# Routed expert down-projection: W3 and second hidden activations fed to TensorE as plain fp32, W3 ring deepened to four, staging buffers and semaphores removed

A Trainium2 kernel in raw Bass, reviewed for correctness before it was run.

## The reference

~~~python
import numpy as np
import jax
import jax.numpy as jnp
def _softmax(x, axis=-1):
    return jax.nn.softmax(x, axis=axis)
def _gelu(x):
    return jax.nn.gelu(x, approximate=True)
def _silu(x):
    return jax.nn.silu(x)
def _sigmoid(x):
    return jax.nn.sigmoid(x)
def _layernorm(x, axis=-1, eps=1e-05):
    m = jnp.mean(x, axis=axis, keepdims=True)
    v = jnp.var(x, axis=axis, keepdims=True)
    return (x - m) / jnp.sqrt(v + eps)
def _scatter_add(tgt, idx, src, axis=0):
    return tgt.at[idx].add(src)
def _segment_sum(src, seg, n):
    return jax.ops.segment_sum(src, seg, n)
kernel_name = 'mk_gnn_ffn_d1_gnn_r64_75e456'
def setup_inputs(seed: int=0):
    np.random.seed(seed)
    _w = jnp.asarray
    def _rec_inputs():
        import jax
        import jax.numpy as jnp
        _gk = jax.random.key(seed)
        x = -0.0003019 + 1 * jax.random.normal(jax.random.fold_in(_gk, 1), (10000, 1024), jnp.float32)
        src = jax.random.randint(jax.random.fold_in(_gk, 2), (5000,), 0, 10000, jnp.int32)
        dst = jax.random.randint(jax.random.fold_in(_gk, 3), (5000,), 0, 10000, jnp.int32)
        _o = jnp.argsort(dst, stable=True)
        src = src[_o]
        dst = dst[_o]
        return (x, src, dst)
    x, src, dst = _rec_inputs()
    def _L0_gnn_setup():
        import jax, jax.numpy as jnp
        import numpy as np
        N = 20000
        E = 5000
        IN = 1024
        HID = 256
        H = 4
        D = HID // H
        OUT = 1024
        EPS = 1e-06
        NEG_SLOPE = 0.2
        key = jax.random.key(seed)
        ks = jax.random.split(key, 8)
        x = jax.random.normal(ks[0], (N, IN), dtype=jnp.float32)
        edge_index = jax.random.randint(ks[1], (2, E), 0, N, dtype=jnp.int64)
        s = 0.02
        return {'x': x, 'edge_index': edge_index, 'rms_w': jnp.ones((IN,), dtype=jnp.float32), 'W_down': jax.random.normal(ks[2], (IN, HID), dtype=jnp.float32) * s, 'Wl': jax.random.normal(ks[3], (HID, HID), dtype=jnp.float32) * s, 'Wr': jax.random.normal(ks[4], (HID, HID), dtype=jnp.float32) * s, 'att': jax.random.normal(ks[5], (H, D), dtype=jnp.float32) * s, 'W_up': jax.random.normal(ks[6], (HID, OUT), dtype=jnp.float32) * s}
    _L0_gnn_all = _L0_gnn_setup()
    _L0_gnn_in = {k: v for k, v in _L0_gnn_all.items() if k in ('rms_w', 'W_down', 'Wl', 'Wr', 'att', 'W_up')}
    del _L0_gnn_all
    def _L0_ffn_setup():
        import jax, jax.numpy as jnp
        import numpy as np
        D_MODEL = 1024
        D_HIDDEN = 64
        NUM_EXPERT = 8
        TOP_K = 2
        B, N = (1, 128)
        def _expert_mlp(x, W1, b1, W2, b2, W3, b3):
            h = jax.nn.gelu(jnp.einsum('bnd,dh->bnh', x, W1) + b1, approximate=False)
            h = jax.nn.gelu(jnp.einsum('bnh,hk->bnk', h, W2) + b2, approximate=False)
            return jnp.einsum('bnh,hd->bnd', h, W3) + b3
        key = jax.random.key(seed)
        ks = jax.random.split(key, 8)
        s1 = 1.0 / np.sqrt(D_MODEL)
        s2 = 1.0 / np.sqrt(D_HIDDEN)
        return {'x': jax.random.normal(ks[0], (B, N, D_MODEL), jnp.float32), 'expert_tokens': jax.random.normal(ks[1], (NUM_EXPERT, D_MODEL), jnp.float32), 'W1': jax.random.normal(ks[2], (NUM_EXPERT, D_MODEL, D_HIDDEN), jnp.float32) * s1, 'b1': jnp.zeros((NUM_EXPERT, D_HIDDEN), jnp.float32), 'W2': jax.random.normal(ks[3], (NUM_EXPERT, D_HIDDEN, D_HIDDEN), jnp.float32) * s2, 'b2': jnp.zeros((NUM_EXPERT, D_HIDDEN), jnp.float32), 'W3': jax.random.normal(ks[4], (NUM_EXPERT, D_HIDDEN, D_MODEL), jnp.float32) * s2, 'b3': jnp.zeros((NUM_EXPERT, D_MODEL), jnp.float32)}
    _L0_ffn_all = _L0_ffn_setup()
    _L0_ffn_in = {k: v for k, v in _L0_ffn_all.items() if k in ('expert_tokens', 'W1', 'b1', 'W2', 'b2', 'W3', 'b3')}
    del _L0_ffn_all
    return {'x': x, 'src': src, 'dst': dst, 'L0_gnn_rms_w': _L0_gnn_in['rms_w'], 'L0_gnn_W_down': _L0_gnn_in['W_down'], 'L0_gnn_Wl': _L0_gnn_in['Wl'], 'L0_gnn_Wr': _L0_gnn_in['Wr'], 'L0_gnn_att': _L0_gnn_in['att'], 'L0_gnn_W_up': _L0_gnn_in['W_up'], 'L0_ffn_expert_tokens': _L0_ffn_in['expert_tokens'], 'L0_ffn_W1': _L0_ffn_in['W1'], 'L0_ffn_b1': _L0_ffn_in['b1'], 'L0_ffn_W2': _L0_ffn_in['W2'], 'L0_ffn_b2': _L0_ffn_in['b2'], 'L0_ffn_W3': _L0_ffn_in['W3'], 'L0_ffn_b3': _L0_ffn_in['b3']}
def reference(x, src, dst, L0_gnn_rms_w, L0_gnn_W_down, L0_gnn_Wl, L0_gnn_Wr, L0_gnn_att, L0_gnn_W_up, L0_ffn_expert_tokens, L0_ffn_W1, L0_ffn_b1, L0_ffn_W2, L0_ffn_b2, L0_ffn_W3, L0_ffn_b3):
    import jax
    import jax.numpy as jnp
    def _L0_gnn_ref(x, edge_index, rms_w, W_down, Wl, Wr, att, W_up):
        import jax, jax.numpy as jnp
        import numpy as np
        N = 20000
        E = 5000
        IN = 1024
        HID = 256
        H = 4
        D = HID // H
        OUT = 1024
        EPS = 1e-06
        NEG_SLOPE = 0.2
        n = x.shape[0]
        ms = jnp.mean(jnp.square(x), axis=-1, keepdims=True)
        x = x * jax.lax.rsqrt(ms + EPS) * rms_w
        x = x @ W_down
        loop = jnp.arange(n, dtype=edge_index.dtype)
        src = jnp.concatenate([edge_index[0], loop])
        dst = jnp.concatenate([edge_index[1], loop])
        xl = (x @ Wl).reshape(n, H, D)
        xr = (x @ Wr).reshape(n, H, D)
        msg = xl[src] + xr[dst]
        act = jnp.where(msg > 0, msg, NEG_SLOPE * msg)
        e = jnp.einsum('ehd,hd->eh', act, att)
        m = jax.ops.segment_max(e, dst, num_segments=n)
        p = jnp.exp(e - m[dst])
        denom = jax.ops.segment_sum(p, dst, num_segments=n)
        alpha = p / (denom[dst] + 1e-16)
        out = jax.ops.segment_sum(alpha[..., None] * xl[src], dst, num_segments=n)
        out = out.reshape(n, HID)
        return out @ W_up
    def _L0_ffn_ref(x, expert_tokens, W1, b1, W2, b2, W3, b3):
        import jax, jax.numpy as jnp
        import numpy as np
        D_MODEL = 1024
        D_HIDDEN = 64
        NUM_EXPERT = 8
        TOP_K = 2
        B, N = (1, 128)
        def _expert_mlp(x, W1, b1, W2, b2, W3, b3):
            h = jax.nn.gelu(jnp.einsum('bnd,dh->bnh', x, W1) + b1, approximate=False)
            h = jax.nn.gelu(jnp.einsum('bnh,hk->bnk', h, W2) + b2, approximate=False)
            return jnp.einsum('bnh,hd->bnd', h, W3) + b3
        scores = jnp.einsum('bnd,ed->bne', x, expert_tokens)
        _, topk_idx = jax.lax.top_k(scores, TOP_K)
        outputs = jnp.zeros_like(x)
        num_expert = W1.shape[0]
        for i in range(num_expert):
            w = jnp.mean((topk_idx == i).astype(x.dtype), axis=-1, keepdims=True)
            y = _expert_mlp(x, W1[i], b1[i], W2[i], b2[i], W3[i], b3[i])
            outputs = outputs + y * w
        return outputs
    edge_index = jnp.stack([src, dst])
    x = x + _L0_gnn_ref(_layernorm(x, axis=-1), edge_index, L0_gnn_rms_w, L0_gnn_W_down, L0_gnn_Wl, L0_gnn_Wr, L0_gnn_att, L0_gnn_W_up)
    x = x + _L0_ffn_ref(_layernorm(x, axis=-1)[None], L0_ffn_expert_tokens, L0_ffn_W1, L0_ffn_b1, L0_ffn_W2, L0_ffn_b2, L0_ffn_W3, L0_ffn_b3)[0]
    return x
_drawn_inputs = setup_inputs
def setup_inputs(seed=0):
    import zlib
    import numpy as np
    out = dict(_drawn_inputs(seed))
    spreads = {'L0_gnn_rms_w': (1.0, 0.2),
     'L0_ffn_b1': (0.0, 0.277),
     'L0_ffn_b2': (0.0, 0.1),
     'L0_ffn_b3': (0.0, 0.1)}
    factors = {'L0_gnn_Wr': 46.19, 'L0_gnn_att': 35.706}
    for name, (base, spread) in spreads.items():
        noise = np.random.default_rng([zlib.crc32(name.encode()), seed]).standard_normal(out[name].shape)
        drawn = base * np.exp(spread * noise) if base else spread * noise
        out[name] = jnp.asarray(drawn.astype(out[name].dtype))
    for name, factor in factors.items():
        out[name] = (out[name] * factor).astype(out[name].dtype)
    return out
~~~

## The kernel before

This version passed the check below.

Parts that the change does not touch are left out, as marked.

~~~python
from contextlib import ExitStack
import concourse.bass as bass
from concourse import mybir
N, D = 10000, 1024
E = 5000
HID, H = 256, 4
HD = HID // H
NE, EH = 8, 64
P, J = 125, 4
G = P * J
NG = N // G
KD = D // 128
KH = HID // 128
MF = NE * EH // 128
HALF = 512
NC = E // P
CG = 2
NBG = NC // CG
TD = 4
CB = 4
NB = NC // CB
SPLIT = 112
LN_EPS, RMS_EPS = 1e-5, 1e-6
SLOPE = 0.2
TABLE = N + E // 2
CPG = NC // NG
MAPW = 100
HV = HID + H
FAR = -1.0e38
PAIRS = NE * NE
CAP = 10240
TT = 256
NS = TT // 128
NT = (N + NE * (NE - 1) // 2 * (TT - 1)) // TT
NX, NI, AHEAD = 8, 16, 5
NOLD, NR, N3 = 4, 4, 3
ROW = D + 8
SLOTS = NE - 1
LAST_PAIR = (NE - 2) * NE + NE - 1
SENT = 520
F32, F32R, BF16, I32 = mybir.dt.float32, mybir.dt.float32r, mybir.dt.bfloat16, mybir.dt.int32
ALU = mybir.AluOpType
ACT = mybir.ActivationFunctionType
AX = mybir.AxisListType
def wait(engine, sem, value):
# ... lines 46 to 48 left out
def build(nc, x, src, dst, rms_w, w_down, wl, wr, att, w_up, tok, w1, b1, w2, b2, w3, b3, out):
    ctx = ExitStack()
    with ctx:
        origin = (nc.sbuf_base + 31) // 32 * 32
        def put(name, shape, dt, at):
            return nc.alloc_sbuf_tensor_at(name, shape, dt, offset=origin + at)
        def run_of(at, *items):
            made = []
            for name, shape, dt in items:
# ... lines 58 to 63 left out
        def sem(name):
            return ctx.enter_context(nc.semaphore(name))
        psum = ctx.enter_context(nc.psum_tensor("psum", [128, 8 * HALF], F32))
        bank = [psum[:, HALF * i:HALF * (i + 1)] for i in range(8)]
        table = nc.dram_tensor("node_table", [TABLE, 2 * HID], F32)
        where_from = nc.dram_tensor("where_from", [N, 1], I32)
        rows_x1 = nc.dram_tensor("rows_x1", [N, ROW], F32)
        lists = nc.dram_tensor("lists", [(PAIRS + 1) * CAP, 1], I32)
# ... lines 72 to 87 left out
        (dst_col, dst_next_col, src_idx, dst_idx, trash, last_of_chunk, eq_last, earlier,
         pe_pair, pexp, flags, through, chunk_flags, at0) = run_of(
            atb,
            ("dst_col", [P + 1, NC], F32), ("dst_next_col", [P, NC], F32), ("src_idx", [P, NC], I32),
            ("dst_idx", [P, NC], I32), ("trash", [P, 1], F32),
            ("last_of_chunk", [NC, 1], F32), ("eq_last", [P, NC], F32), ("earlier", [NC, NC], F32),
            ("pe_pair", [P, 2, H, NC], F32), ("pexp", [P, 2, H, NC], F32), ("flags", [2 * NC, 2, P], F32),
            ("through", [2 * NC, 2, P], F32), ("chunk_flags", [2 * NC, 2, H], F32))
        (beats, ties, onehot, steps, slot_f, edges_end) = run_of(
            atb,
            ("beats", [P, J, NE, NE], F32), ("ties", [P, J, NE, NE], F32), ("onehot", [P, 2, J, PAIRS], F32R),
            ("steps", [P, J, PAIRS], F32), ("slot_f", [P, J], F32))
        (gl1, h1_hi, h1_lo, gl2, h2_hi, h2_lo, sel_st, routed_end) = run_of(
            0,
            ("gl1", [128, TT], F32), ("h1_hi", [128, TT], F32R), ("h1_lo", [128, TT], F32R),
            ("gl2", [128, TT], F32), ("h2_hi", [128, 2, TT], F32R), ("h2_lo", [128, 2, TT], F32R),
            ("sel_st", [128, 2, 128], F32R))
        xn1, xn_end = run_of(routed_end, ("xn1", [128, D], F32))
        idx_in = put("idx_in", [128, NI, NS], I32, edges_end)
        (ident, b3_hl, sel_t, b1p, b2p, b_raw, tile_tab, at1) = run_of(
            at0,
            ("ident", [128, 128], F32), ("b3_hl", [128, D], F32R), ("sel_t", [128, NE, NE], F32),
            ("b1p", [128, NE, NE], F32), ("b2p", [128, NE, NE], F32), ("b_raw", [128, 2, NE], F32),
            ("tile_tab", [1, 4, NT], I32))
        wup_hi, wup_lo, w1_tab, at2 = run_of(
            at1,
            ("wup_hi", [128, KH, D], F32R), ("wup_lo", [128, KH, D], F32R),
            ("w1_tab", [128, NE, 2, KD, EH], F32R))
        wup_raw = put("wup_raw", [128, KH, D], F32, at1 + KH * D * 4)
        w1_raw = put("w1_raw", [128, NE, 2, KD, EH], F32, at1 + 2 * KH * D * 4)
        xt_hi, xt_lo, _ = run_of(at1, ("xt_hi", [128, KD, TT], F32R), ("xt_lo", [128, KD, TT], F32R))
        w2_tab, at3 = run_of(at2, ("w2_tab", [128, SLOTS, 2 * EH], F32R))
        w2_raw = put("w2_raw", [128, SLOTS, 2 * EH], F32, at2)
# ... lines 121 to 144 left out
        wup_t, b_end = run_of(at5, ("wup_t", [128, KD, HID], F32))
        max_t, seg, tips, tip_row, carried, carried_t, _ = run_of(
            at4, ("max_t", [2 * NC, 2, P], F32), ("seg", [2 * NC, 2, 2, P], F32), ("tips", [2 * NC, 2, 2], F32),
            ("tip_row", [H, 3, 2 * NC], F32), ("carried", [H, 2, 2 * NC + 1], F32), ("carried_t", [2 * NC, 2, H], F32))
        (smat, tot, rden, lsb, carry, _) = run_of(
            at4,
            ("smat", [P + 1, 2, CB, P], F32), ("tot", [P, CB, H], F32),
            ("rden", [P, CB, H], F32), ("lsb", [NC, HV], F32), ("carry", [NC, HV], F32))
        (cx1, cx2, agg, aggt_hi, aggt_lo, c_end) = run_of(
            at3,
            ("cx1", [P, J, ROW], F32), ("cx2", [P, J, ROW], F32), ("agg", [P, 2, J, HID], F32),
            ("aggt_hi", [128, 2, KH, G], F32R), ("aggt_lo", [128, 2, KH, G], F32R))
        at_cx0 = (nc.sbuf_usable_end - origin - J * ROW * 4) // 32 * 32
        cx = [put("cx0", [P, J, ROW], F32, at_cx0), cx1, cx2]
        xb, xn0, w3_raw, st_w1, st_w2, st_w3, r_end = run_of(
            at3,
            ("xb", [128, NX, NS, ROW], F32), ("xn0", [128, D], F32), ("w3_raw", [128, N3, D], F32),
            ("st_w1", [128, 2, 2, KD, 128], F32R), ("st_w2", [128, 2, 2, 128], F32R), ("st_w3", [128, N3, 2, D], F32R))
        tail = put("tail", [128, NOLD * NS * ROW], F32, at3)
        xn = [xn0, xn1]
        assert c_end <= at_cx0 and edges_end + NI * NS * 4 <= at0 and xn_end <= at0, (c_end, at_cx0, edges_end, xn_end, at0)
        assert origin + max(a_end, b_end, r_end) <= nc.sbuf_usable_end, (a_end, b_end, r_end, nc.sbuf_usable_end - origin)
        consts = sem("consts")
        raw_idx, raw_small, raw_wa, raw_wlr, raw_wc = (
            sem("raw_idx"), sem("raw_small"), sem("raw_wa"), sem("raw_wlr"), sem("raw_wc"))
        raw_dst_row, raw_w2 = sem("raw_dst_row"), sem("raw_w2")
        setup_v, setup_t, setup_p = sem("setup_v"), sem("setup_t"), sem("setup_p")
# ... lines 172 to 205 left out
        turns = sem("turns")
        r_col, r_row, r_tab = sem("r_col"), sem("r_row"), sem("r_tab")
        idx_loaded = [sem(f"idx_loaded{b}") for b in range(2)]
        r_clear = sem("r_clear")
        rows_in = [sem(f"rows_in{b}") for b in range(NR)]
        rows_out = [sem(f"rows_out{b}") for b in range(NR)]
        r_xn, r_tp, r_hi, r_lo, r_h1, r_g1, r_h1hi, r_h1lo = (
            sem("r_xn"), sem("r_tp"), sem("r_hi"), sem("r_lo"), sem("r_h1"), sem("r_g1"), sem("r_h1hi"),
            sem("r_h1lo"))
        r_h2, r_g2, r_h2hi, r_h2lo, r_y, r_res = (
            sem("r_h2"), sem("r_g2"), sem("r_h2hi"), sem("r_h2lo"), sem("r_y"), sem("r_res"))
        r_w1, r_w2, r_w3hi, r_w3lo, r_sel = sem("r_w1"), sem("r_w2"), sem("r_w3hi"), sem("r_w3lo"), sem("r_sel")
        w2_up, w3_in = sem("w2_up"), sem("w3_in")
        x_g = x.rearrange("(g p j) d -> g p (j d)", p=P, j=J)
        out_g = out.rearrange("(g p j) d -> g p (j d)", p=P, j=J)
        t_g = table[0:N, :].rearrange("(g p j) d -> g p (j d)", p=P, j=J)
        t_half = table[:, :].rearrange("n (a d) -> (n a) d", a=2)
        t_edge = t_half[2 * N:2 * N + E, :].rearrange("(p c) d -> p c d", p=P)
        T_A, S_A, H_A, X_A = bank[0:3], bank[3], bank[4:6], bank[6:8]
        BANK_A = [0, 1, 2, 0, 1, 2, 0, 1]
        BACK_A = [1, 1, 4, 2, 2, 2, 2, 2]
        UP, T_C, SC, RK = bank[0:4], bank[4:6], bank[6], bank[7]
        T_R, H1, H2, Y = bank[0:2], bank[2], bank[3], bank[4:8]
        ranks = RK[0:P, 0:J * PAIRS].rearrange("p (j b) -> p j b", j=J)
        x1_g = rows_x1[:, :].rearrange("(g p j) d -> g p (j d)", p=P, j=J)
# ... lines 231 to 246 left out
        FILL = 2 * CG * 16
        def wait_gathered(engine, b, t):
            wait(engine, gathered[t], FILL // TD * (b - t) + FILL)
        T_STORED = [32 * (NG // 2), 32 * (NG // 2) + 32]
# ... lines 251 to 262 left out
        def _(sp):
# ... lines 264 to 273 left out
            sp.dma_start(rmsw[:, :], rms_w.rearrange("(k p) -> p k", p=128),
                         allow_slow_non_contiguous=True).then_inc(raw_wa, 16)
            load_x(1, 1)
            sp.dma_start(wlr_raw[:, :, 0:HID], wl.rearrange("(k p) n -> p k n", p=128)).then_inc(raw_wlr, 16)
# ... lines 278 to 280 left out
            for r in (0, NC):
                sp.dma_start(idx_rows[r:r + NC, 1, 0:P], dst.rearrange("(c p) -> c p", p=P)).then_inc(raw_idx, 16)
                sp.dma_start(idx_rows[r + 1:r + NC, 1, P:P + 1],
                             dst[0:(NC - 1) * P].rearrange("(c p) -> c p", p=P)[:, P - 1:P],
                             allow_slow_non_contiguous=True).then_inc(raw_idx, 16)
                sp.dma_start(idx_rows[r:r + NC - 1, 2, 0:P],
                             dst[1:1 + (NC - 1) * P].rearrange("(c p) -> c p", p=P)).then_inc(raw_idx, 16)
# ... lines 288 to 292 left out
            for n, rows in enumerate((b1, b2)):
                for a in range(2):
                    sp.dma_start(b_raw[EH * a:EH * (a + 1), n, :], rows.rearrange("e h -> h e"),
                                 allow_slow_non_contiguous=True).then_inc(raw_small, 16)
            sp.wait_ge(setup_p, 2)
            for n in range((PAIRS + 1) * CAP // (128 * SENT)):
# ... lines 299 to 318 left out
            def load_cx(g):
                for rows in (slice(0, SPLIT), slice(SPLIT, P)):
                    sp.dma_start(cx[g % 3][rows, :, 0:D],
                                 x_g[g, rows, :].rearrange("p (j d) -> p j d", j=J)).then_inc(cx_loaded[g % 3], 16)
            sp.wait_ge(b_lsb, 2)
            sp.dma_start(xls[P:P + 1, :, :], carry[:, :]).then_inc(carry_put, 16)
# ... lines 325 to 354 left out
            def load_list(t):
                off = sp.value_load(tile_tab[0:1, 0, t:t + 1], min_val=0, max_val=(PAIRS + 1) * CAP - TT)
                if t >= NI:
                    sp.wait_ge(rows_out[(t - NI) % NR], 32 * ((t - NI) // NR + 1))
                wait(sp, idx_loaded[t % 2], 16 * (t // 2))
                sp.dma_start(idx_in[:, t % NI, :],
                             lists[bass.ds(off, TT), :].rearrange("(p s) a -> p (s a)", s=NS)
                             ).then_inc(idx_loaded[t % 2], 16)
            def upper_w2(t):
                slot = sp.value_load(tile_tab[0:1, 2, t:t + 1], min_val=0, max_val=SLOTS - 1)
                wait(sp, r_h2, t - 1)
                wait(sp, w2_up, 16 * t)
                sp.dma_start(w2_part(t, 1).bitcast(F32),
                             w2_tab[EH:2 * EH, bass.ds(slot, 1), :].rearrange("p a (v k) -> p (a v) k", v=2).bitcast(F32)
                             ).then_inc(w2_up, 16)
            def load_w3(t):
                for a in range(2):
                    slot = sp.value_load(tile_tab[0:1, 1 + a, t:t + 1], min_val=0, max_val=SLOTS - 1)
                    if a == 0:
                        wait(sp, r_w3lo, t - N3 + 1)
                        wait(sp, w3_in, 32 * t)
                    sp.dma_start(w3_raw[EH * a:EH * (a + 1), t % N3, :],
                                 w3[bass.ds(slot + a, 1), :, :].rearrange("e h n -> (e h) n")).then_inc(w3_in, 16)
            sp.wait_ge(r_tab, 1)
            for par in range(2):
                sp.wait_ge(list_put[par], 16 * J * (NG // 2))
            for t in range(AHEAD):
                load_list(t)
            for b in range(3):
                sp.wait_ge(x1_put[b], 32 * ((NG - b + 2) // 3))
            load_w3(0)
            load_w3(1)
            sp.wait_ge(w2_lo, 1)
            sp.wait_ge(cleared, 3)
            upper_w2(0)
            load_w3(2)
            load_list(AHEAD)
            load_list(AHEAD + 1)
            for t in range(NT):
                if t + 1 < NT:
                    upper_w2(t + 1)
                if t + N3 < NT:
                    load_w3(t + N3)
                if t + AHEAD + 2 < NT:
                    load_list(t + AHEAD + 2)
            for b in range(NR):
                sp.wait_ge(rows_out[b], 32 * ((NT - b + NR - 1) // NR))
        @block.gpsimd
        def _(pool):
            pool.memset(idx_rows[:, :, :], -1)
            pool.memset(tok_st[:, :, :].bitcast(F32), 0.0)
            pool.memset(ident[:, :], 0.0).then_inc(consts, 1)
# ... lines 407 to 510 left out
            def lower_w2_table():
                pool.wait_ge(w2_hi, 1)
                pool.tensor_tensor(w2_tab[:, :, EH:2 * EH], w2_raw[:, :, EH:2 * EH], w2_tab[:, :, 0:EH].bitcast(F32),
                                   ALU.subtract).then_inc(w2_lo, 1)
            pool.wait_ge(map_loaded, 16)
            for par in range(2):
# ... lines 517 to 530 left out
            def clear_rows(t):
                pool.memset(xb[:, t % NX, :, D:D + 2], 0.0).then_inc(r_clear, 1)
            def take_rows(t):
                b = t % NR
                if t >= NX:
                    pool.wait_ge(rows_out[(t - NX) % NR], 32 * ((t - NX) // NR + 1))
                wait(pool, rows_in[b], 32 * (t // NR))
                pool.wait_ge(idx_loaded[t % 2], 16 * (t // 2 + 1))
                if t < NOLD:
                    pool.wait_ge(r_clear, t + 1)
                elif t < NX:
                    pool.wait_ge(cleared, 4)
                else:
                    pool.wait_ge(r_clear, NOLD + t - NX + 1)
                for s in range(NS):
                    pool.indirect_dma_start(
                        out=xb[:, t % NX, s, :], out_offset=None, in_=rows_x1[:, :],
                        in_offset=bass.IndirectOffsetOnAxis(ap=idx_in[:, t % NI, s:s + 1], axis=0),
                        bounds_check=N - 1, oob_is_err=False).then_inc(rows_in[b], 16)
            def lower_w3(t):
                pool.wait_ge(r_w3hi, t + 1)
                pool.tensor_tensor(st_w3[:, t % N3, 1, :], w3_raw[:, t % N3, :], st_w3[:, t % N3, 0, :].bitcast(F32),
                                   ALU.subtract).then_inc(r_w3lo, 1)
            def put_rows(t):
                b = t % NR
                pool.wait_ge(r_res, 4 * (t + 1))
                if t + NX < NT:
                    clear_rows(t + NX)
                wait(pool, rows_out[b], 32 * (t // NR))
                for s in range(NS):
                    pool.indirect_dma_start(
                        out=out[:, :],
                        out_offset=bass.IndirectOffsetOnAxis(ap=idx_in[:, t % NI, s:s + 1], axis=0),
                        in_=xb[:, t % NX, s, 0:D], in_offset=None, bounds_check=N - 1, oob_is_err=False
                    ).then_inc(rows_out[b], 16)
            for b in range(3):
                pool.wait_ge(x1_put[b], 32 * ((NG - b + 2) // 3))
            for t in range(NOLD):
                clear_rows(t)
            take_rows(0)
            take_rows(1)
            lower_w3(0)
            for t in range(2, AHEAD):
                take_rows(t)
            for t in range(NT):
                if t + AHEAD < NT:
                    take_rows(t + AHEAD)
                if t >= 1:
                    lower_w3(t)
                if t >= 1:
                    put_rows(t - 1)
            put_rows(NT - 1)
        @block.scalar
        def _(act):
            def norm(g, par, j):
                act.wait_ge(a_nb, g + 1)
                wait(act, a_tp, KD * (g - 1))
                act.activation(axn[:, par, j, :], ax[:, par, D * j:D * (j + 1)], ACT.Identity,
                               bias=nbias[:, par, j:j + 1], scale=rstd[:, par, j:j + 1]).then_inc(a_xn, 1)
            def high(g, k):
                t = KD * g + k
                act.wait_ge(a_tp, t + 1)
                wait(act, a_mm, t - 3)
                act.activation(axt_hi[:, k % 4, :], T_A[BANK_A[k]][:, 0:G], ACT.Copy).then_inc(a_hi, 1)
            def body(g, par):
                norms = {5: (0,), 6: (1,), 7: (2, 3)} if isinstance(g, int) and g == 0 else {j + 2: (j,) for j in range(J)}
# ... lines 597 to 603 left out
                for m in range(KH):
                    act.wait_ge(a_mm, KD * (g + 1))
                    wait(act, a_lr, J * (g - 1))
                    act.activation(ht_hi[:, par, m, :], H_A[m][:, 0:G], ACT.Copy).then_inc(a_hhi, 1)
                act.wait_ge(a_sc, g + 1)
                wait(act, a_sct, g)
                act.activation(sc_t[:, :], S_A[:, 0:G], ACT.Copy).then_inc(a_scp, 1)
                if has(g, -1):
                    empty_lr(g - 1, 1 - par, 0)
# ... lines 613 to 617 left out
            def empty_lr(g, par, j):
                act.wait_ge(a_lr, J * g + j + 1)
                wait(act, t_stored[par], 16 * (g - par))
                act.activation(trow[:, par, 2 * HID * j:2 * HID * (j + 1)], X_A[0][0:P, :],
                               ACT.Copy).then_inc(a_ev_s, 1)
            def store_table(g, par):
                act.wait_ge(a_ev_s, 2 * (g + 1))
# ... lines 625 to 629 left out
            act.activation(tok_c[:, :, :], tok_t, ACT.Copy)
            act.activation(tok_st[:, :, 0:NE], tok_t, ACT.Copy).then_inc(tok_split, 1)
            for j in range(J):
                norm(0, 0, j)
            high(0, 0)
            high(0, 1)
            act.wait_ge(raw_wlr, 16 * 2)
            act.activation(wlr_hi[:, :, :], wlr_raw[:, :, :], ACT.Copy).then_inc(wlr_split, 1)
            pairs(act, body, 2)
            store_table(NG - 2, 0)
            for half in range(2):
# ... lines 641 to 644 left out
                for rows in (slice(0, SPLIT), slice(SPLIT, P)):
                    act.dma_start(t_g[NG - 1, rows, columns], trow[rows, 1, columns]).then_inc(t_stored[1], 16)
            def split_piece(b):
                if b == WP0:
                    act.wait_ge(raw_wc, 16 * (1 + KD))
                hi, _, raw = weight_piece(b - WP0)
                act.activation(hi, raw, ACT.Copy).then_inc(b_split_s, 1)
            def body_b(b, t):
                if 0 <= b - WP0 < WPIECES:
# ... lines 654 to 659 left out
                wait_gathered(act, b, t)
                act.activation(xld[:, bass.ds(CG * b, CG), :], td[:, t, :, 0:HID], ACT.Copy).then_inc(b_xld, 1)
                act.wait_ge(b_sum, b + 1)
                wait(act, b_red, 2 * (b - 1))
                act.activation(msg[:, t % 2, :, :, :], messages(t % 2), ACT.Copy, scale=SLOPE).then_inc(b_slope, 1)
            batches_of_gathers(act, body_b)
            act.wait_ge(b_max, 5)
# ... lines 667 to 675 left out
            def split_agg(g):
                for m in range(KH):
                    act.wait_ge(c_atp, KH * g + m + 1)
                    wait(act, c_up, 8 * (g - 1))
                    act.activation(aggt_hi[:, g % 2, m, :], T_C[m][:, 0:G], ACT.Copy).then_inc(c_ahi, 1)
            split_agg(0)
            for g in range(NG):
                if g + 1 < NG:
                    split_agg(g + 1)
                if g == S0:
                    act.wait_ge(raw_w2, 16 * 2)
                    act.activation(w2_tab[:, :, 0:EH], w2_raw[:, :, EH:2 * EH], ACT.Copy).then_inc(w2_hi, 1)
            def norm_r(t):
                b = t % NX
                act.wait_ge(rows_in[t % NR], 32 * (t // NR + 1))
                wait(act, r_tp, 4 * t)
                for s in range(NS):
                    act.activation(xn[s][:, :], xb[:, b, s, 0:D], ACT.Identity, bias=xb[:, b, s, D + 1:D + 2],
                                   scale=xb[:, b, s, D:D + 1]).then_inc(r_xn, 1)
            def high_r(t, q):
                act.wait_ge(r_tp, 4 * t + q + 1)
                wait(act, r_h1, 4 * (t - 1) + q + 1)
                act.activation(xt_hi[:, 2 * q:2 * q + 2, :].rearrange("p k n -> p (k n)"), T_R[q % 2], ACT.Copy
                               ).then_inc(r_hi, 1)
            def gelu_1(t, pair):
                act.wait_ge(r_h1, 4 * (t + 1))
                wait(act, r_h1lo, t)
                act.activation(gl1[:, :], H1[:, 0:TT], ACT.Gelu, bias=b1_of(pair)).then_inc(r_g1, 1)
                act.wait_ge(r_g1, t + 1)
                wait(act, r_h2, t)
                act.activation(h1_hi[:, :], gl1[:, :], ACT.Copy).then_inc(r_h1hi, 1)
            def gelu_2(t, pair):
                act.wait_ge(r_h2, t + 1)
                wait(act, r_h2lo, t)
                act.activation(gl2[:, :], H2[:, 0:TT], ACT.Gelu, bias=b2_of(pair)).then_inc(r_g2, 1)
                act.wait_ge(r_g2, t + 1)
                wait(act, r_y, 4 * (t - 1))
                act.activation(h2_hi[:, t % 2, :], gl2[:, :], ACT.Copy).then_inc(r_h2hi, 1)
            def b1_of(pair):
                return b1p[:, :, :].rearrange("p i j -> p (i j)")[:, bass.ds(pair, 1)]
            def b2_of(pair):
                return b2p[:, :, :].rearrange("p i j -> p (i j)")[:, bass.ds(pair, 1)]
            def choose(t, pair):
                wait(act, r_y, 4 * (t - 1))
                act.activation(sel_st[:, t % 2, :],
                               sel_t[:, :, :].rearrange("p i j -> p (i j)")[:, bass.ds(pair, 1)].broadcast_to([128, 128]),
                               ACT.Copy).then_inc(r_sel, 1)
            def pair_of(t):
                return act.value_load(tile_tab[0:1, 3, t:t + 1], min_val=0, max_val=PAIRS - 1)
            def upper_w3(t):
                act.wait_ge(w3_in, 32 * (t + 1))
                wait(act, r_y, 4 * (t - N3 + 1))
                act.activation(st_w3[:, t % N3, 0, :], w3_raw[:, t % N3, :], ACT.Copy).then_inc(r_w3hi, 1)
            act.wait_ge(r_tab, 1)
            for b in range(3):
                act.wait_ge(x1_put[b], 32 * ((NG - b + 2) // 3))
            upper_w3(0)
            norm_r(0)
            high_r(0, 0)
            high_r(0, 1)
            for t in range(NT):
                high_r(t, 2)
                high_r(t, 3)
                if t + 1 < NT:
                    norm_r(t + 1)
                pair = pair_of(t)
                gelu_1(t, pair)
                if t + 1 < NT:
                    high_r(t + 1, 0)
                    high_r(t + 1, 1)
                gelu_2(t, pair)
                choose(t, pair)
                if t + 1 < NT:
                    upper_w3(t + 1)
        @block.vector
        def _(dve):
            def bn(g, par, piece, src_tile, done):
                j, n = piece // 2, piece % 2
                dve.bn_stats(stat[:, j, 6 * n:6 * n + 6],
                             src_tile[:, HALF * n:HALF * (n + 1)]).then_inc(done, 1)
            def moments(g, par, bn_sem, aggr_sem, var_sem, scale, shift):
                dve.wait_ge(bn_sem, 8 * (g + 1))
                dve.sem_inc(turns, 1)
# ... lines 759 to 786 left out
            dve.tensor_tensor(tok_st[:, :, NE:2 * NE], X_A[1][:, 0:KD * NE].rearrange("p (k e) -> p k e", e=NE),
                              tok_st[:, :, 0:NE].bitcast(F32), ALU.subtract).then_inc(tok_split, 1)
            def low(g, k):
                dve.wait_ge(a_hi, KD * g + k + 1)
                dve.tensor_tensor(axt_lo[:, k % 4, :], T_A[BANK_A[k]][:, 0:G], axt_hi[:, k % 4, :].bitcast(F32),
                                  ALU.subtract).then_inc(a_lo, 1)
            dve.wait_ge(raw_wa, 16 * 2)
            for k in range(KD):
# ... lines 795 to 876 left out
            def body(g, par):
# ... lines 878 to 899 left out
                for m in range(KH):
                    dve.wait_ge(a_hhi, KH * g + m + 1)
                    dve.tensor_tensor(ht_lo[:, par, m, :], H_A[m][:, 0:G],
                                      ht_hi[:, par, m, :].bitcast(F32), ALU.subtract).then_inc(a_hlo, 1)
                if has(g, 1):
                    low(g + 1, 0)
# ... lines 906 to 922 left out
            def split_low(b):
                hi, lo, raw = weight_piece(b - WP0)
                dve.wait_ge(b_split_s, b - WP0 + 1)
                if b == WP0:
                    dve.wait_ge(wupt_tp, 4)
                dve.tensor_tensor(lo, raw, hi.bitcast(F32), ALU.subtract).then_inc(w1_split_v, 1)
            def routing_weights():
                dve.wait_ge(m2_mm, 1)
                product = bank[4][:, 0:KH * NE].rearrange("p (m e) -> p m e", m=KH)
                dve.tensor_copy(m2_hi[:, :, :], product).then_inc(m2_split, 1)
                dve.wait_ge(m2_split, 1)
                dve.tensor_tensor(m2_lo[:, :, :], product, m2_hi[:, :, :].bitcast(F32), ALU.subtract
# ... lines 935 to 1005 left out
            for kind in range(2):
                dve.wait_ge(b_back, 2)
                dve.tensor_tensor(pe_pair[:, kind, :, :], pe_pair[:, kind, :, :],
                                  bank[2][0:P, 0:H * NC].rearrange("p (h c) -> p h c", h=H),
                                  ALU.subtract).then_inc(b_max, 1)
            dve.wait_ge(b_exp, 1)
            dve.tensor_copy(xls[0:P, :, HID:HV], pexp[:, 0, :, :].rearrange("p h c -> p c h"))
# ... lines 1013 to 1031 left out
            def finish(b, par):
# ... lines 1033 to 1039 left out
                dve.wait_ge(b_self, b + 1)
                dve.tensor_tensor(rows, sums[:, :, 0:HID], rows, ALU.add).then_inc(b_den, 1)
                dve.wait_ge(b_den, 3 * b + 1)
                dve.reciprocal(rden[:, :, :], tot[:, :, :]).then_inc(b_den, 1)
# ... lines 1044 to 1064 left out
            def low_agg(g, m):
                dve.wait_ge(c_ahi, KH * g + m + 1)
                dve.tensor_tensor(aggt_lo[:, g % 2, m, :], T_C[m][:, 0:G], aggt_hi[:, g % 2, m, :].bitcast(F32),
                                  ALU.subtract).then_inc(c_alo, 1)
            def residual(g, u):
                j, n = u // 2, u % 2
# ... lines 1071 to 1176 left out
            dve.wait_ge(c_rk2, NG)
            dve.tensor_tensor(count, ranks[:, 0, :], bcap[:, :], ALU.subtract).then_inc(r_col, 1)
            dve.wait_ge(r_col, 1)
            dve.tensor_scalar(tiles_of.bitcast(I32), count, float(TT - 1), None, ALU.add).then_inc(r_col, 1)
            dve.wait_ge(r_col, 2)
            dve.tensor_scalar(below.bitcast(I32), tiles_of.bitcast(I32), 8, None, ALU.logical_shift_right
# ... lines 1183 to 1209 left out
            dve.wait_ge(r_row, 1)
            dve.tensor_copy(tile_tab[:, :, :], SC[0:1, 0:4 * 128].rearrange("a (q t) -> a q t", q=4)[:, :, 0:NT]
                            ).then_inc(r_tab, 1)
            def low_r(t, q):
                dve.wait_ge(r_hi, 4 * t + q + 1)
                dve.tensor_tensor(xt_lo[:, 2 * q:2 * q + 2, :].rearrange("p k n -> p (k n)"), T_R[q % 2],
                                  xt_hi[:, 2 * q:2 * q + 2, :].rearrange("p k n -> p (k n)").bitcast(F32),
                                  ALU.subtract).then_inc(r_lo, 1)
            def low_1(t):
                dve.wait_ge(r_h1hi, t + 1)
                wait(dve, r_h2, t)
                dve.tensor_tensor(h1_lo[:, :], gl1[:, :], h1_hi[:, :].bitcast(F32), ALU.subtract).then_inc(r_h1lo, 1)
            def low_2(t):
                dve.wait_ge(r_h2hi, t + 1)
                wait(dve, r_y, 4 * (t - 1))
                dve.tensor_tensor(h2_lo[:, t % 2, :], gl2[:, :], h2_hi[:, t % 2, :].bitcast(F32), ALU.subtract
                                  ).then_inc(r_h2lo, 1)
            def result(t, u):
                s, n = u // 2, u % 2
                dve.wait_ge(r_y, 4 * t + u + 1)
                piece = xb[:, t % NX, s, HALF * n:HALF * (n + 1)]
                dve.scalar_tensor_tensor(piece, Y[u], 0.5, piece, ALU.mult, ALU.add).then_inc(r_res, 1)
            def first_of(t):
                return dve.value_load(tile_tab[0:1, 1, t:t + 1], min_val=0, max_val=SLOTS - 1)
            def second_of(t):
                return dve.value_load(tile_tab[0:1, 2, t:t + 1], min_val=0, max_val=SLOTS - 1)
            def stage_w1(t, a, e):
                wait(dve, r_h1, 4 * (t - 1))
                dve.tensor_copy(
                    st_w1[:, t % 2, :, :, EH * a:EH * (a + 1)].rearrange("p v k h -> p (v k) h"),
                    w1_tab[:, bass.ds(e + a, 1), :, :, :].rearrange("p e v k h -> p (e v k) h")).then_inc(r_w1, 1)
            def lower_w2(t, e):
                wait(dve, r_h2, t - 1)
                dve.tensor_copy(w2_part(t, 0),
                                w2_tab[0:EH, bass.ds(e, 1), :].rearrange("p a (v k) -> p (a v) k", v=2)
                                ).then_inc(r_w2, 1)
            for b in range(3):
                dve.wait_ge(x1_put[b], 32 * ((NG - b + 2) // 3))
            dve.memset(st_w2[:, :, :, :].bitcast(F32), 0.0).then_inc(cleared, 1)
            dve.memset(xb[:, NOLD:NX, :, :], 0.0).then_inc(cleared, 1)
            dve.wait_ge(r_tab, 1)
            e = first_of(0)
# ... lines 1252 to 1258 left out
            for t in range(NT):
# ... lines 1260 to 1265 left out
                    stage_w1(t + 1, 1, second_of(t + 1))
                low_1(t)
                if t >= 1:
                    result(t - 1, 0)
                    result(t - 1, 1)
                if more:
                    lower_w2(t + 1, e)
                    low_r(t + 1, 0)
                    low_r(t + 1, 1)
                low_2(t)
                if t >= 1:
                    result(t - 1, 2)
                    result(t - 1, 3)
            for u in range(4):
                result(NT - 1, u)
        @block.tensor
        def _(pe):
            def product(out_ap, left, right, start, stop):
                pe.matmul(out_ap, left[0], right[0], start=start, stop=False, skip_group_check=True)
                pe.matmul(out_ap, left[0], right[1], start=False, stop=False, skip_group_check=True)
                return pe.matmul(out_ap, left[1], right[0], start=False, stop=stop, skip_group_check=True)
            def small_setup():
                pe.wait_ge(setup_v, 3)
# ... lines 1289 to 1430 left out
            pe.matmul(bank[4][0:NC, 0:HV], earlier[:, :], lsb[:, :], start=True, stop=True,
                      skip_group_check=True).then_inc(b_l, 1)
            def segment_sums(b, par):
                pe.wait_ge(b_sb, b + 1)
# ... lines 1435 to 1526 left out
            def hidden1(t, q):
                pe.wait_ge(r_lo, 4 * t + q + 1)
                if q == 0:
                    pe.wait_ge(r_w1, 2 * (t + 1))
                    wait(pe, r_g1, t)
                for k in (2 * q, 2 * q + 1):
# ... lines 1533 to 1535 left out
            def hidden2(t):
                pe.wait_ge(r_w2, t + 1)
                pe.wait_ge(w2_up, 16 * (t + 1))
                wait(pe, r_g2, t)
                pe.wait_ge(r_h1lo, t + 1)
                weights = st_w2[:, t % 2, 0, :], st_w2[:, t % 2, 1, :]
                product(H2[:, 0:TT], weights, (h1_hi[:, :], h1_lo[:, :]), True, True).then_inc(r_h2, 1)
            def down(t, u):
                s, n = u // 2, u % 2
                if u == 0:
                    pe.wait_ge(r_sel, t + 1)
                    pe.wait_ge(r_w3hi, t + 1)
                    pe.wait_ge(r_w3lo, t + 1)
                    pe.wait_ge(r_h2lo, t + 1)
                wait(pe, r_res, 4 * (t - 1) + u + 1)
                rows = slice(128 * s, 128 * (s + 1))
                pe.matmul(Y[u], sel_st[:, t % 2, :], b3_hl[:, HALF * n:HALF * (n + 1)], start=True, stop=False,
                          skip_group_check=True)
                product(Y[u], (h2_hi[:, t % 2, rows], h2_lo[:, t % 2, rows]),
                        (st_w3[:, t % N3, 0, HALF * n:HALF * (n + 1)], st_w3[:, t % N3, 1, HALF * n:HALF * (n + 1)]),
                        False, True).then_inc(r_y, 1)
            turn_r(0, 0)
            turn_r(0, 1)
            for t in range(NT):
                turn_r(t, 2)
                hidden1(t, 0)
                turn_r(t, 3)
                hidden1(t, 1)
                hidden1(t, 2)
                hidden1(t, 3)
                if t >= 1:
                    down(t - 1, 0)
                    down(t - 1, 1)
                if t + 1 < NT:
                    turn_r(t + 1, 0)
                    turn_r(t + 1, 1)
# ... lines 1572 to 1577 left out
_INS = ["x", "src", "dst", "L0_gnn_rms_w", "L0_gnn_W_down", "L0_gnn_Wl", "L0_gnn_Wr", "L0_gnn_att", "L0_gnn_W_up",
        "L0_ffn_expert_tokens", "L0_ffn_W1", "L0_ffn_b1", "L0_ffn_W2", "L0_ffn_b2", "L0_ffn_W3", "L0_ffn_b3"]
def kernel(**inputs):
# ... lines 1581 to 1585 left out
    for name in _INS:
        a = np.ascontiguousarray(inputs[name])
        arrays[f"in_{name}"] = a
        args.append(nc.dram_tensor(f"in_{name}", a.shape, mybir.dt.from_np(a.dtype), kind="ExternalInput").ap())
    args.append(nc.dram_tensor("out_0", (N, D), F32, kind="ExternalOutput").ap())
# ... lines 1591 to 1594 left out
~~~

## The change

The last expert layer no longer splits its operands into F32R high and low halves. `gelu_2` writes the activations straight into a two-slot fp32 `gl2`, and TensorE multiplies them by the loaded `w3_raw` in one fp32 matmul that accumulates onto the bias matmul. This removes `upper_w3`, `lower_w3`, `low_2`, their tables and four semaphores from ScalarE, GpSimd and VectorE. `w3_raw` becomes a four-slot ring that is released by the matmuls themselves, through `r_y`.

~~~diff
--- before.py
+++ after.py
@@ -32,9 +32,9 @@
 TT = 256
 NS = TT // 128
 NT = (N + NE * (NE - 1) // 2 * (TT - 1)) // TT
 NX, NI, AHEAD = 8, 16, 5
-NOLD, NR, N3 = 4, 4, 3
+NOLD, NR, N3 = 4, 4, 4
 ROW = D + 8
 SLOTS = NE - 1
 LAST_PAIR = (NE - 2) * NE + NE - 1
 SENT = 520
@@ -96,13 +96,12 @@
         (beats, ties, onehot, steps, slot_f, edges_end) = run_of(
             atb,
             ("beats", [P, J, NE, NE], F32), ("ties", [P, J, NE, NE], F32), ("onehot", [P, 2, J, PAIRS], F32R),
             ("steps", [P, J, PAIRS], F32), ("slot_f", [P, J], F32))
-        (gl1, h1_hi, h1_lo, gl2, h2_hi, h2_lo, sel_st, routed_end) = run_of(
+        (gl1, h1_hi, h1_lo, gl2, sel_st, routed_end) = run_of(
             0,
             ("gl1", [128, TT], F32), ("h1_hi", [128, TT], F32R), ("h1_lo", [128, TT], F32R),
-            ("gl2", [128, TT], F32), ("h2_hi", [128, 2, TT], F32R), ("h2_lo", [128, 2, TT], F32R),
-            ("sel_st", [128, 2, 128], F32R))
+            ("gl2", [128, 2, TT], F32), ("sel_st", [128, 2, 128], F32R))
         xn1, xn_end = run_of(routed_end, ("xn1", [128, D], F32))
         idx_in = put("idx_in", [128, NI, NS], I32, edges_end)
         (ident, b3_hl, sel_t, b1p, b2p, b_raw, tile_tab, at1) = run_of(
             at0,
@@ -155,12 +154,12 @@
             ("cx1", [P, J, ROW], F32), ("cx2", [P, J, ROW], F32), ("agg", [P, 2, J, HID], F32),
             ("aggt_hi", [128, 2, KH, G], F32R), ("aggt_lo", [128, 2, KH, G], F32R))
         at_cx0 = (nc.sbuf_usable_end - origin - J * ROW * 4) // 32 * 32
         cx = [put("cx0", [P, J, ROW], F32, at_cx0), cx1, cx2]
-        xb, xn0, w3_raw, st_w1, st_w2, st_w3, r_end = run_of(
+        xb, xn0, w3_raw, st_w1, st_w2, r_end = run_of(
             at3,
             ("xb", [128, NX, NS, ROW], F32), ("xn0", [128, D], F32), ("w3_raw", [128, N3, D], F32),
-            ("st_w1", [128, 2, 2, KD, 128], F32R), ("st_w2", [128, 2, 2, 128], F32R), ("st_w3", [128, N3, 2, D], F32R))
+            ("st_w1", [128, 2, 2, KD, 128], F32R), ("st_w2", [128, 2, 2, 128], F32R))
         tail = put("tail", [128, NOLD * NS * ROW], F32, at3)
         xn = [xn0, xn1]
         assert c_end <= at_cx0 and edges_end + NI * NS * 4 <= at0 and xn_end <= at0, (c_end, at_cx0, edges_end, xn_end, at0)
         assert origin + max(a_end, b_end, r_end) <= nc.sbuf_usable_end, (a_end, b_end, r_end, nc.sbuf_usable_end - origin)
@@ -211,11 +210,10 @@
         rows_out = [sem(f"rows_out{b}") for b in range(NR)]
         r_xn, r_tp, r_hi, r_lo, r_h1, r_g1, r_h1hi, r_h1lo = (
             sem("r_xn"), sem("r_tp"), sem("r_hi"), sem("r_lo"), sem("r_h1"), sem("r_g1"), sem("r_h1hi"),
             sem("r_h1lo"))
-        r_h2, r_g2, r_h2hi, r_h2lo, r_y, r_res = (
-            sem("r_h2"), sem("r_g2"), sem("r_h2hi"), sem("r_h2lo"), sem("r_y"), sem("r_res"))
-        r_w1, r_w2, r_w3hi, r_w3lo, r_sel = sem("r_w1"), sem("r_w2"), sem("r_w3hi"), sem("r_w3lo"), sem("r_sel")
+        r_h2, r_g2, r_y, r_res = sem("r_h2"), sem("r_g2"), sem("r_y"), sem("r_res")
+        r_w1, r_w2, r_sel = sem("r_w1"), sem("r_w2"), sem("r_sel")
         w2_up, w3_in = sem("w2_up"), sem("w3_in")
         x_g = x.rearrange("(g p j) d -> g p (j d)", p=P, j=J)
         out_g = out.rearrange("(g p j) d -> g p (j d)", p=P, j=J)
         t_g = table[0:N, :].rearrange("(g p j) d -> g p (j d)", p=P, j=J)
@@ -370,9 +368,9 @@
             def load_w3(t):
                 for a in range(2):
                     slot = sp.value_load(tile_tab[0:1, 1 + a, t:t + 1], min_val=0, max_val=SLOTS - 1)
                     if a == 0:
-                        wait(sp, r_w3lo, t - N3 + 1)
+                        wait(sp, r_y, 4 * (t - N3 + 1))
                         wait(sp, w3_in, 32 * t)
                     sp.dma_start(w3_raw[EH * a:EH * (a + 1), t % N3, :],
                                  w3[bass.ds(slot + a, 1), :, :].rearrange("e h n -> (e h) n")).then_inc(w3_in, 16)
             sp.wait_ge(r_tab, 1)
@@ -392,10 +390,10 @@
             load_list(AHEAD + 1)
             for t in range(NT):
                 if t + 1 < NT:
                     upper_w2(t + 1)
-                if t + N3 < NT:
-                    load_w3(t + N3)
+                if t + N3 - 1 < NT:
+                    load_w3(t + N3 - 1)
                 if t + AHEAD + 2 < NT:
                     load_list(t + AHEAD + 2)
             for b in range(NR):
                 sp.wait_ge(rows_out[b], 32 * ((NT - b + NR - 1) // NR))
@@ -546,12 +544,8 @@
                     pool.indirect_dma_start(
                         out=xb[:, t % NX, s, :], out_offset=None, in_=rows_x1[:, :],
                         in_offset=bass.IndirectOffsetOnAxis(ap=idx_in[:, t % NI, s:s + 1], axis=0),
                         bounds_check=N - 1, oob_is_err=False).then_inc(rows_in[b], 16)
-            def lower_w3(t):
-                pool.wait_ge(r_w3hi, t + 1)
-                pool.tensor_tensor(st_w3[:, t % N3, 1, :], w3_raw[:, t % N3, :], st_w3[:, t % N3, 0, :].bitcast(F32),
-                                   ALU.subtract).then_inc(r_w3lo, 1)
             def put_rows(t):
                 b = t % NR
                 pool.wait_ge(r_res, 4 * (t + 1))
                 if t + NX < NT:
@@ -568,16 +562,13 @@
             for t in range(NOLD):
                 clear_rows(t)
             take_rows(0)
             take_rows(1)
-            lower_w3(0)
             for t in range(2, AHEAD):
                 take_rows(t)
             for t in range(NT):
                 if t + AHEAD < NT:
                     take_rows(t + AHEAD)
-                if t >= 1:
-                    lower_w3(t)
                 if t >= 1:
                     put_rows(t - 1)
             put_rows(NT - 1)
         @block.scalar
@@ -705,13 +696,10 @@
                 wait(act, r_h2, t)
                 act.activation(h1_hi[:, :], gl1[:, :], ACT.Copy).then_inc(r_h1hi, 1)
             def gelu_2(t, pair):
                 act.wait_ge(r_h2, t + 1)
-                wait(act, r_h2lo, t)
-                act.activation(gl2[:, :], H2[:, 0:TT], ACT.Gelu, bias=b2_of(pair)).then_inc(r_g2, 1)
-                act.wait_ge(r_g2, t + 1)
                 wait(act, r_y, 4 * (t - 1))
-                act.activation(h2_hi[:, t % 2, :], gl2[:, :], ACT.Copy).then_inc(r_h2hi, 1)
+                act.activation(gl2[:, t % 2, :], H2[:, 0:TT], ACT.Gelu, bias=b2_of(pair)).then_inc(r_g2, 1)
             def b1_of(pair):
                 return b1p[:, :, :].rearrange("p i j -> p (i j)")[:, bass.ds(pair, 1)]
             def b2_of(pair):
                 return b2p[:, :, :].rearrange("p i j -> p (i j)")[:, bass.ds(pair, 1)]
@@ -721,16 +709,11 @@
                                sel_t[:, :, :].rearrange("p i j -> p (i j)")[:, bass.ds(pair, 1)].broadcast_to([128, 128]),
                                ACT.Copy).then_inc(r_sel, 1)
             def pair_of(t):
                 return act.value_load(tile_tab[0:1, 3, t:t + 1], min_val=0, max_val=PAIRS - 1)
-            def upper_w3(t):
-                act.wait_ge(w3_in, 32 * (t + 1))
-                wait(act, r_y, 4 * (t - N3 + 1))
-                act.activation(st_w3[:, t % N3, 0, :], w3_raw[:, t % N3, :], ACT.Copy).then_inc(r_w3hi, 1)
             act.wait_ge(r_tab, 1)
             for b in range(3):
                 act.wait_ge(x1_put[b], 32 * ((NG - b + 2) // 3))
-            upper_w3(0)
             norm_r(0)
             high_r(0, 0)
             high_r(0, 1)
             for t in range(NT):
@@ -744,10 +727,8 @@
                     high_r(t + 1, 0)
                     high_r(t + 1, 1)
                 gelu_2(t, pair)
                 choose(t, pair)
-                if t + 1 < NT:
-                    upper_w3(t + 1)
         @block.vector
         def _(dve):
             def bn(g, par, piece, src_tile, done):
                 j, n = piece // 2, piece % 2
@@ -1218,13 +1199,8 @@
             def low_1(t):
                 dve.wait_ge(r_h1hi, t + 1)
                 wait(dve, r_h2, t)
                 dve.tensor_tensor(h1_lo[:, :], gl1[:, :], h1_hi[:, :].bitcast(F32), ALU.subtract).then_inc(r_h1lo, 1)
-            def low_2(t):
-                dve.wait_ge(r_h2hi, t + 1)
-                wait(dve, r_y, 4 * (t - 1))
-                dve.tensor_tensor(h2_lo[:, t % 2, :], gl2[:, :], h2_hi[:, t % 2, :].bitcast(F32), ALU.subtract
-                                  ).then_inc(r_h2lo, 1)
             def result(t, u):
                 s, n = u // 2, u % 2
                 dve.wait_ge(r_y, 4 * t + u + 1)
                 piece = xb[:, t % NX, s, HALF * n:HALF * (n + 1)]
@@ -1271,9 +1247,8 @@
                 if more:
                     lower_w2(t + 1, e)
                     low_r(t + 1, 0)
                     low_r(t + 1, 1)
-                low_2(t)
                 if t >= 1:
                     result(t - 1, 2)
                     result(t - 1, 3)
             for u in range(4):
@@ -1543,18 +1518,16 @@
             def down(t, u):
                 s, n = u // 2, u % 2
                 if u == 0:
                     pe.wait_ge(r_sel, t + 1)
-                    pe.wait_ge(r_w3hi, t + 1)
-                    pe.wait_ge(r_w3lo, t + 1)
-                    pe.wait_ge(r_h2lo, t + 1)
+                    pe.wait_ge(w3_in, 32 * (t + 1))
+                    pe.wait_ge(r_g2, t + 1)
                 wait(pe, r_res, 4 * (t - 1) + u + 1)
                 rows = slice(128 * s, 128 * (s + 1))
                 pe.matmul(Y[u], sel_st[:, t % 2, :], b3_hl[:, HALF * n:HALF * (n + 1)], start=True, stop=False,
                           skip_group_check=True)
-                product(Y[u], (h2_hi[:, t % 2, rows], h2_lo[:, t % 2, rows]),
-                        (st_w3[:, t % N3, 0, HALF * n:HALF * (n + 1)], st_w3[:, t % N3, 1, HALF * n:HALF * (n + 1)]),
-                        False, True).then_inc(r_y, 1)
+                pe.matmul(Y[u], gl2[:, t % 2, rows], w3_raw[:, t % N3, HALF * n:HALF * (n + 1)], start=False, stop=True,
+                          skip_group_check=True).then_inc(r_y, 1)
             turn_r(0, 0)
             turn_r(0, 1)
             for t in range(NT):
                 turn_r(t, 2)
~~~

## The check

The check is the build for the chip, then a run in the instruction-level simulator with its race detector on. The run must end, and the outputs must be finite and agree with the reference within bounds. The ways it can end:

A. it passes
B. a data race: two accesses to the same memory (SBUF, PSUM or DRAM) that nothing orders, a PSUM bank conflict among them
C. a semaphore race: a wait that different increments can meet, or an increment or clear that is not ordered with a wait and can change what the wait sees
D. deadlock or hang: instructions wait on each other for ever, whether the build finds the cycle, the simulator stops, or the run times out
E. NaN or inf turns up in an output or on the way
F. wrong values: finite, but they differ from the reference by more than the check allows
G. a read of memory that was never written or still holds another tile's data, or an access out of bounds
H. the build refuses the kernel: no space, an operand or instruction that the hardware rules do not allow, or a check of the builder such as low-precision accumulation
I. the chip stops the program with an error

## The review, before the run

**W3 ring.** SP writes `w3_raw[.., t % N3, ..]` and PE reads it in `down`.
- Read after write: `pe.wait_ge(w3_in, 32 * (t + 1))`. Each tile adds 2 × 16. `load_w3(t)` first waits `w3_in` at `32 * t`, so no increment of a later tile can stand in for tile t.
- Write after read: `wait(sp, r_y, 4 * (t - N3 + 1))` is `4 * (t - 3)`, which means tiles 0..t-4 have finished all four `down` calls. Slot t % 4 was last used by tile t-4, so the count is exact.
- Coverage: tiles 0, 1 and 2 are loaded before the loop. Trip t then loads t+3 while t+3 < NT = 66, so every tile is loaded once. The two 64-partition halves fill the whole slot.

**`gl2`.** ACT writes slot t % 2 after `wait(act, r_y, 4 * (t - 1))`, so tile t-2 has been fully read. PE reads it after `pe.wait_ge(r_g2, t + 1)`. DVE no longer reads it, so dropping the `r_h2lo` wait is right. `H2` (bank 3) is rewritten by `hidden2` after `wait(pe, r_g2, t)`, and its only reader is `gelu_2`.

**Lost transitive ordering.** The removed waits also tied engines together, so each neighbour was checked.
- `xt_hi` and `xt_lo` are released through `r_h1`, which PE raises only after `r_lo`.
- `h1_hi` and `h1_lo` are released through `r_h2`, which follows `r_h1lo`.
- `Y[u]` is released through `r_res`.
- `xb` is released through `rows_out` and `r_clear`.
- `st_w1` and `st_w2` use `r_h1` and `r_h2`.

None of these needed `r_w3hi`, `r_w3lo`, `r_h2hi` or `r_h2lo`.

**Deadlock.** In trip t, SP issues `upper_w2(t + 1)` and then blocks on `r_y >= 4t`, which is tile t-1's `down` in PE trip t. `hidden2(t)` needs `upper_w2(t)` from SP trip t-1. Before that, SP needed only `r_y >= 4(t-2)`, reached in PE trip t-2.

Likewise `load_list(t + 7)` waits behind tile t-1, but that work needs gathers only up to tile t+1. `gelu_2(t)` needs `r_y >= 4(t-1)`, reached in PE trip t-1. Every edge points backwards.

**Layout.** In the run at offset 0, `gl2` now spans 3072–5120, `sel_st` 5120–6144 and `xn1` 6144–10240. `xn1` previously spanned 9216–13312. All these bytes were already overwritten in the routed phase, so only the time of first write changes.

The part of `xn1` at 6144–9216 is now written earlier, by `norm_r(0)`. That call follows `r_tab`, all of `x1_put`, and `rows_in[0]`. The last depends on `idx_loaded[0]`, which SP raises only after every `list_put`. Readers from the earlier phase should therefore have finished. Because the tenants of that range are not visible, this place deserves the least trust.

Above `at3`, the sizes are 66048 + 4096 + 16384 + 16384 + 2048 = 104960 bytes, against 125440 before. The old layout fitted, so `cx0` begins at or beyond about `at3` + 108900. The moved `st_w1` and `st_w2` therefore stay clear of it, and their writes still follow `x1_put`.

**Operands and numerics.** Both operands of the new matmul are F32, with 128 stationary columns and 512 moving columns. That fits one PSUM bank and the 512-column limit on the Trainium skill's TensorE page. The F32R bias matmul opens the group with `start=True` on the same 512 columns and 128 partitions, and the fp32 matmul adds with `start=False`. A plain fp32 matmul already exists elsewhere (`earlier` by `lsb`). Full fp32 operands are no less precise than the three-term split. Pad rows hold finite data and are not stored.

**Leftover names.** The shown code has no remaining use of the removed tiles or semaphores.

Chances: A 0.90, B 0.04, C 0.01, D 0.01, E 0.005, F 0.01, G 0.01, H 0.01, I 0.005.
Forecast: A

## The result

The version passed the check. It also gave the right result on a Trainium2 chip.

## An earlier try

An earlier version of this change deadlocked:

~~~text
DeadlockException: Deadlock detected!
simulate(): machine quiescent with 9 timeline(s) still parked — deadlock:
  core 0 I-13620: parked on SemWait { wait: SyncWait { sync_type: semaphore, id: 244, ant_name: Some("r_y"), wait_mode: sem_ge_imm, wait_value: Some(7), wait_reg: None }, receive_overhead_ns: 7 }
  core 0 I-13622: parked on DeviceAcquire { device: Engine { engine: DVE, component: WAIT_STAGE }, role: OTHER, parts: DeviceParts { mask: 65535, mode: 0 } }
  core 0 I-13624: parked on DeviceAcquire { device: Engine { engine: DVE, component: WAIT_STAGE }, role: OTHER, parts: DeviceParts { mask: 65535, mode: 0 } }
  core 0 I-13626: parked on DeviceAcquire { device: Engine { engine: DVE, component: WAIT_STAGE }, role: OTHER, parts: DeviceParts { mask: 65535, mode: 0 } }
  core 0 I-13628: parked on DeviceAcquire { device: Engine { engine: DVE, component: WAIT_STAGE }, role: OTHER, parts: DeviceParts { mask: 65535, mode: 0 } }
  core 0 I-21159: parked on SemWait { wait: SyncWait { sync_type: semaphore, id: 249, ant_name: Some("w2_up"), wait_mode: sem_ge_imm, wait_value: Some(48), wait_reg: None }, receive_overhead_ns: 12 }
[cut]
~~~

From that version to this one:

~~~diff
--- before.py
+++ after.py
@@ -385,20 +385,20 @@
             sp.wait_ge(w2_lo, 1)
             sp.wait_ge(cleared, 3)
             upper_w2(0)
             load_w3(2)
             load_list(AHEAD)
             load_list(AHEAD + 1)
             for t in range(NT):
                 if t + 1 < NT:
                     upper_w2(t + 1)
-                if t + N3 < NT:
-                    load_w3(t + N3)
+                if t + N3 - 1 < NT:
+                    load_w3(t + N3 - 1)
                 if t + AHEAD + 2 < NT:
                     load_list(t + AHEAD + 2)
             for b in range(NR):
                 sp.wait_ge(rows_out[b], 32 * ((NT - b + NR - 1) // NR))
         @block.gpsimd
         def _(pool):
             pool.memset(idx_rows[:, :, :], -1)
             pool.memset(tok_st[:, :, :].bitcast(F32), 0.0)
             pool.memset(ident[:, :], 0.0).then_inc(consts, 1)
~~~

## Which parts matter

Each of these was run through the same check:

- the change without its part at lines 159 to 374 (from `xb, xn0, w3_raw, st_w1, st_w2, st_w3, r_end = run_of(`) of the kernel before: was refused by the build ("AssertionError: SBUF tensor st_w3_182 at offset=199328 size=32768 overflows SBUF (232096 > 229376) /   line 1565, in kernel: build(nc, *args) /   line 158, in build: xb, xn0, w3_raw, st_w1, st_w2, st_w3, r_end = run_of(")

## Why

**W3 ring coverage (the earlier try decides).** `load_w3(0)`, `load_w3(1)` and `load_w3(2)` run before the SP loop. With `N3 = 4`, the passing version loads tile `t + N3 - 1` in trip t, so trip 0 loads tile 3 and no tile is skipped.

The earlier try kept `load_w3(t + N3)`. Trip 0 then asked for tile 4, and tile 3 was never loaded. Inside that call SP meets `wait(sp, w3_in, 32 * t)`, which is 128. The three earlier loads give 3 × 32 = 96, and only SP's own later `load_w3` calls raise `w3_in`. SP waits there for itself.

In code order, trip 0's `upper_w2(1)` stands before that wait and trip 1's `upper_w2(2)` after it. So `w2_up` stops at 32. This fits the two parks in the dump:
- `w2_up` at 48 is `hidden2(2)` on PE, from `pe.wait_ge(w2_up, 16 * (t + 1))`. The other wait that could name 48 is in SP's `upper_w2(3)`, which SP never reaches.
- `r_y` at 7 is `result(1, 2)` on DVE, from `4 * t + u + 1`. All other visible waits on `r_y` other than `result` are multiples of 4.

The dump is cut before any SP park, so the 128 wait is read from the code. PE's order between `hidden2(2)` and `down(1, 2)` lies in lines left out. The only difference between the two versions is the load index, so that slip is settled as the cause.

**W3 ring reuse.** `wait(sp, r_y, 4 * (t - N3 + 1))` is `4 * (t - 3)`, so tiles 0 to t-4 have finished all four `down` calls before slot t % 4 is refilled. A bound one tile weaker would let the DMA overwrite rows that PE may still read (not run). On the read side, `pe.wait_ge(w3_in, 32 * (t + 1))` is exact because each load first waits for all earlier ones.

**Space.** With the part that removes `st_w3` left out, the build refused `st_w3` at offset 199328: its 4 × 2 × 1024 × 4 = 32768 bytes would end at 232096, which is 2720 past 229376. With `st_w3` also sized by `N3`, a depth of four therefore did not fit; a four-slot `w3_raw` beside a three-slot `st_w3` was not run. `st_w3` followed `st_w2` in the run, so 199328 is also where the new run ends. The old run, 20480 bytes longer, ended at 219808 and satisfied its assert. `cx0` takes 16512 bytes below the usable end, so it starts no lower than about 203265, and the moved `st_w1` and `st_w2` stay clear of it. The refused build stopped at allocation, so it says nothing about the semaphore edits in the same part.

**`gl2`.** ACT writes slot t % 2 after `wait(act, r_y, 4 * (t - 1))`, so tile t-2 has been read. PE reads it after `pe.wait_ge(r_g2, t + 1)`. With a single slot and the same wait, `gelu_2(t)` could overwrite what `down(t - 1, u)` still reads (not run). `H2` keeps its guard, `wait(pe, r_g2, t)`.

**`xn1`.** It moved from 9216–13312 to 6144–10240 in the run at offset 0. `norm_r(0)` writes it after `r_tab`, `x1_put` and `rows_in[0]`, and the last follows `idx_loaded[0]` and every `list_put`. The pass, with the race detector on, agrees. Some earlier tenants are in lines left out.

**Numerics.** The F32R bias matmul starts `Y[u]` on 512 columns and 128 partitions, and the fp32 matmul adds on the same region with `start=False`. `r_y` still rises once per `down`. The outputs agreed with the reference.

**Not settled.** No run shows whether a three-deep ring would also pass, nor any timing.

## On a chip

A simulator pass alone does not show that silicon adds a plain fp32 matmul onto a group opened by an F32R matmul as the simulator does; the Trainium skill's page on PSUM describes accumulation bits that only a comparison with a reference can check. Here the reported right result on a Trainium2 chip closes that for this kernel's output. Nothing shown measures its speed there.

## The review in hindsight

The forecast of A was right. The step that decided it was the coverage count: "tiles 0, 1 and 2 are loaded before the loop. Trip t then loads t+3 while t+3 < NT = 66, so every tile is loaded once." That is the place where the earlier try hung, and checking the preload against the loop index is what separates the two versions.

The layout arithmetic also held. The claim that `st_w1` and `st_w2` stay clear of `cx0` fits the offset 199328 in the refused build; `at3` is not printed, so that offset does not by itself check the 104960-byte total, which follows from the shapes.

There is a small gap. The deadlock paragraph follows SP's wait on `r_y` but does not name `wait(sp, r_h2, t - 1)` inside `upper_w2`. In SP trip t that wait asks for r_h2 >= t, which is `hidden2` of tile t-1, so it also points backwards and the conclusion stands.

## What to carry to other kernels

When a ring's depth constant changes, recount the preloads before the loop against the first index the loop loads; in the earlier try the depth went from 3 to 4 while three preloads stayed, and the skipped tile hung the kernel. A producer that waits for its own count to reach "all earlier tiles" will park on a skipped tile, and the parks seen on other engines may be only consequences. When a staging step is removed, check that the release wait moves to the new last reader with the slot depth counted, and that the memory it frees pays for the deeper ring.
